# A change to a kernel

A Trainium2 kernel in Tile for eight cores. Each change is traced through the code before it is run; then its result is given, and at the end why.

## The inputs

From the reference program:

~~~python
kernel_name = 'mk_recurrent_d1_jaxref_r8_50cd53'
~~~

The reference program's inputs, by name, type and shape, before any split over the cores:

~~~text
L0_attn_hidden_states: bfloat16 [8, 512, 128]
L0_attn_Wq: bfloat16 [256, 128]
L0_attn_bq: bfloat16 [256]
L0_attn_Wk: bfloat16 [256, 128]
L0_attn_bk: bfloat16 [256]
L0_attn_Wv: bfloat16 [256, 128]
L0_attn_bv: bfloat16 [256]
L0_attn_Wo: bfloat16 [128, 256]
L0_attn_bo: bfloat16 [128]
L0_ffn_wq: bfloat16 [128, 128]
L0_ffn_wk: bfloat16 [128, 128]
L0_ffn_wv: bfloat16 [128, 128]
L0_ffn_wp: bfloat16 [128, 128]
L0_ffn_wo: bfloat16 [128, 128]
L0_ffn_ln1_g: bfloat16 [128]
L0_ffn_ln1_b: bfloat16 [128]
L0_ffn_ln2_g: bfloat16 [128]
L0_ffn_ln2_b: bfloat16 [128]
L0_ffn_sel_w: bfloat16 [128, 32]
L0_ffn_keys: bfloat16 [32, 128, 128]
L0_ffn_values: bfloat16 [32, 128, 128]
~~~

## The kernel

This version passes the check below.

~~~python
import numpy as np
import concourse.bass as bass
import concourse.tile as tile
from concourse import mybir
F32 = mybir.dt.float32
F16 = mybir.dt.float16
BF16 = mybir.dt.bfloat16
ALU = mybir.AluOpType
AF = mybir.ActivationFunctionType
AX = mybir.AxisListType
S, D, H, E = 512, 128, 16, 32
NF = 59
NKEEP = 54
R_Q = 2 * NF
R_M = R_Q + 8
SHIFT = 70.0
R_OK = 1e33
def input_shard_spec():
    return {"L0_attn_hidden_states": (("core_a", "core_b", "hbm"), None, None)}
def _tables():
    f = 1.0 / 10000.0 ** (np.arange(0, D, 2, dtype=np.float64) / D)
    low = f[NKEEP:]
    n = NF - NKEEP
    lo2, hi2 = low[-1] ** 2, low[0] ** 2
    th = np.cos((2 * np.arange(n) + 1) * np.pi / (2 * n))
    nodes2 = (lo2 + hi2) / 2 + (hi2 - lo2) / 2 * th
    nodes = np.sqrt(nodes2)
    L = np.ones((n, len(low)))
    for a in range(n):
        for c in range(n):
            if c != a:
                L[a] *= (low**2 - nodes2[c]) / (nodes2[a] - nodes2[c])
    fr = np.concatenate([f[:NKEEP], nodes])
    csin = np.zeros((NF, 64))
    ccos = np.zeros((NF, 64))
    csin[:NKEEP, :NKEEP] = ccos[:NKEEP, :NKEEP] = np.eye(NKEEP)
    ccos[NKEEP:, NKEEP:] = L
    csin[NKEEP:, NKEEP:] = L * low[None, :] / nodes[:, None]
    mg = np.zeros((128, 2, 128))
    mg[:64, 0, :NF] = csin.T
    mg[64:, 0, NF:R_Q] = ccos.T
    mg[64:, 1, :NF] = ccos.T
    mg[:64, 1, NF:R_Q] = -csin.T
    ident_q = np.zeros((128, 2, 128))
    for g in range(4):
        for d in range(8):
            ident_q[32 * g + d, 0, R_Q + d] = 1.0
    tok = (4 * np.arange(128)[None, :] + np.arange(4)[:, None]).reshape(-1)
    ang = fr[:, None] * tok[None, :]
    phi = np.zeros((128, S))
    phi[:NF], phi[NF:R_Q] = np.sin(ang), np.cos(ang)
    phi[R_M] = 1.0
    rc = np.zeros((128, S))
    rs = np.zeros((128, S))
    rc[:NF] = rc[NF:R_Q] = np.cos(ang)
    rs[:NF] = rs[NF:R_Q] = np.sin(ang)
    rc[R_Q : R_Q + 8] = 1.0
    rot = np.concatenate([np.stack([rc[:, 256 * h : 256 * h + 256], rs[:, 256 * h : 256 * h + 256]], 1) for h in (0, 1)], 1)
    return mg, ident_q, phi, rot
def kernel(tc, ins, outs):
    nc = tc.nc
    out = outs[0]
    mg, ident_q, phi, rot_np = _tables()
    mgf = mg.reshape(128, 256)
    mg_hi = mgf.astype(np.float16)
    mg_lo = (mgf - mg_hi.astype(np.float64)).astype(np.float16)
    c_16 = nc.inline_tensor(
        np.concatenate([np.eye(128), mg_hi, mg_lo, ident_q.reshape(128, 256)], axis=1).astype(np.float16), name="c_16"
    )
    c_id32 = nc.inline_tensor(np.eye(128).astype(np.float32), name="c_id32")
    c_rot = nc.inline_tensor(rot_np.astype(np.float32).reshape(128, 1024), name="c_rot")
    c_phi = nc.inline_tensor(phi.astype(np.float16), name="c_phi")
    A = lambda n: ins["L0_attn_" + n]
    W = lambda n: ins["L0_ffn_" + n]
    v, s, g, t = nc.vector, nc.scalar, nc.gpsimd, nc.tensor
    sc8 = float(1.0 / np.sqrt(8.0))
    sc128 = float(1.0 / np.sqrt(128.0))
    with (
        tc.sbuf_pool(name="const", bufs=1) as cp,
        tc.sbuf_pool(name="work", bufs=3) as wk,
        tc.sbuf_pool(name="pbuf", bufs=4) as pb,
        tc.sbuf_pool(name="fallback", bufs=1) as fb,
        tc.psum_pool(name="ps_a", bufs=2) as psa,
        tc.psum_pool(name="ps_st", bufs=2) as pst,
        tc.psum_pool(name="ps_m", bufs=1) as psm,
        tc.psum_pool(name="ps_s", bufs=1) as pss,
        tc.manual_schedule(engines={mybir.EngineType.PE, mybir.EngineType.DVE, mybir.EngineType.Activation, mybir.EngineType.Pool}),
    ):
        s.preload_act_table_set("natural_log_exp_and_others")
        x = cp.tile([128, 4, 128], BF16, name="x")
        nc.sync.dma_start(out=x[:], in_=A("hidden_states").rearrange("o (p f) d -> p (o f) d", f=4))
        wraw = {n: cp.tile([128, 128], BF16, name="raw_" + n) for n in ("wq", "wk", "wp", "wv", "wo")}
        s.dma_start(out=wraw["wp"][:], in_=W("wp")[:, :])
        c16 = cp.tile([128, 896], F16, name="c16")
        s.dma_start(out=c16[:], in_=c_16[:, :])
        id16 = c16[:, 0:128]
        for n in ("wk", "wq"):
            s.dma_start(out=wraw[n][:], in_=W(n)[:, :])
        vecs = cp.tile([128, 4], BF16, name="vecs")
        ld = nc.sync.dma_start
        for k, n in enumerate(("ln1_g", "ln1_b")):
            ld(out=vecs[:, k : k + 1], in_=W(n).rearrange("(p o) -> p o", o=1))
        id32t = cp.tile([128, 128], F32, name="id32")
        id32 = id32t[:]
        ld(out=id32, in_=c_id32[:, :])
        kst = [cp.tile([128, 4, S], F16, name=f"kst{q}") for q in range(4)]
        aw = cp.tile([128, 3, 2, 128], BF16, name="aw")
        for k, n in enumerate(("Wq", "Wk")):
            ld(out=aw[:, k], in_=A(n).rearrange("(h p) d -> p h d", h=2))
        abq = cp.tile([128, 2, 2], BF16, name="abq")
        ld(out=abq[:, 0, :], in_=A("bq").rearrange("(h p) -> p h", h=2))
        ld(out=kst[0][:], in_=c_phi[:, :].unsqueeze(1).to_broadcast([128, 4, S]))
        rot = cp.tile([128, 2, 2, 256], F32, name="rot")
        rv = c_rot[:, :].rearrange("p (h a b) -> p h a b", h=2, a=2)
        ld(out=rot[:, 0], in_=rv[:, 0])
        ld(out=wraw["wv"][:], in_=W("wv")[:, :])
        ld(out=aw[:, 2], in_=A("Wv").rearrange("(h p) d -> p h d", h=2))
        awo = cp.tile([128, 2, 128], BF16, name="awo")
        ld(out=awo[:], in_=A("Wo").rearrange("d (h e) -> d h e", h=2))
        ld(out=abq[:, 1, :], in_=A("bv").rearrange("(h p) -> p h", h=2))
        abo = cp.tile([1, 128], BF16, name="abo")
        ld(out=abo[:], in_=A("bo").rearrange("(o d) -> o d", o=1))
        mhalf = cp.tile([128, 4], F32, name="mhalf")
        g.memset(mhalf[:], -0.5)
        wpsp = cp.tile([128, 4, 4, 32], BF16, name="wpsp")
        v.memset(wpsp[:], 0.0)
        wsp = cp.tile([128, 4, 4, 32], F16, name="wsp")
        g.memset(wsp[:], 0.0)
        ones = cp.tile([1, 128], BF16, name="ones")
        g.memset(ones[:], 1.0)
        vaug = cp.tile([128, 4, H, 9], F16, name="vaug")
        g.memset(vaug[:], 1.0)
        w16 = cp.tile([128, 3, 128], F16, name="w16")
        idb = cp.tile([128, 128], BF16, name="idb")
        vecf = cp.tile([128, 4], F32, name="vecf")
        g.tensor_copy(wpsp[:, :, :, 0:8], wraw["wp"][:].rearrange("p (t g d) -> p t g d", t=4, g=4))
        g.tensor_copy(w16[:, 0, :], wraw["wk"][:])
        g.tensor_copy(wsp[:, :, :, 0:8], wraw["wq"][:].rearrange("p (t g d) -> p t g d", t=4, g=4))
        g.tensor_copy(idb[:], id16)
        dummy = cp.tile([128, 512], BF16, name="dummy")
        v.memset(dummy[:], 0.0)
        idle_ps = pst.tile([128, 512], F32, name="idle_ps", tag="st")
        def warm(k):
            for _ in range(k):
                t.matmul(idle_ps[:], dummy[:, 0:128], dummy[:], start=True, stop=True)
        warm(9)
        st6 = wk.tile([128, 4, 6], F32, name="st6")
        mv = cp.tile([128, 4, 2], F32, name="mv")
        for b in range(4):
            v.bn_stats(st6[:, b, :], x[:, b, :])
        for b in range(4):
            v.bn_aggr(mv[:, b, :], st6[:, b, :])
        r12 = cp.tile([128, 2, 4], F32, name="r12")
        v.tensor_scalar(r12[:, 1, :], mv[:, :, 1], 1.0 + 1e-5, 1e-10, op0=ALU.mult, op1=ALU.add)
        v.tensor_scalar(r12[:, 0, :], mv[:, :, 1], 1e-5, None, op0=ALU.add)
        g.tensor_tensor(r12[:], r12[:], mhalf[:].unsqueeze(1).to_broadcast([128, 2, 4]), op=ALU.pow)
        wg = cp.tile([128, 4, 2, 128], F16, name="wg")
        def build_wg(q, copy):
            ps = pss.tile([128, 256], F32, name="wg_ps", tag="s")
            w = wpsp[:, q].rearrange("p g d -> p (g d)")
            t.matmul(ps[:], id16, c16[:, 640:896], start=True, stop=False)
            t.matmul(ps[:], w, c16[:, 128:384], start=False, stop=False)
            t.matmul(ps[:], w, c16[:, 384:640], start=False, stop=True)
            copy(wg[:, q].rearrange("p a c -> p (a c)"), ps[:])
        z = cp.tile([128, 4, 128], F32, name="z")
        xn16 = cp.tile([128, 4, 128], F16, name="xn16")
        nmr = cp.tile([128, 4], F32, name="nmr")
        v.tensor_copy(vecf[:, 0:2], vecs[:, 0:2])
        x1h = cp.tile([128, S], F16, name="x1h")
        x1f = cp.tile([128, S], F32, name="x1f")
        x1l = cp.tile([128, S], F16, name="x1l")
        zt_ps = psm.tile([128, S], F32, name="zt_ps", tag="m")
        halves = (slice(0, 256), slice(256, 512))
        for b in range(4):
            v.tensor_scalar(z[:, b, :], x[:, b, :], mv[:, b, 0:1], r12[:, 1, b : b + 1], op0=ALU.subtract, op1=ALU.mult)
            t.transpose(zt_ps[:, 128 * b : 128 * (b + 1)], z[:, b, :], id32)
            if b % 2:
                c = halves[b // 2]
                s.activation(x1h[:, c], zt_ps[:, c], AF.Identity, scale=vecf[:, 0:1], bias=vecf[:, 1:2])
        for c in halves:
            v.tensor_scalar(x1f[:, c], zt_ps[:, c], vecf[:, 0:1], vecf[:, 1:2], op0=ALU.mult, op1=ALU.add)
        for c in halves:
            v.tensor_sub(x1l[:, c], x1f[:, c], x1h[:, c])
        v.scalar_tensor_tensor(nmr[:], mv[:, :, 0], -1.0, r12[:, 0, :], op0=ALU.mult, op1=ALU.mult)
        build_wg(0, s.copy)
        warm(3)
        def xn16_block(b):
            s.activation(xn16[:, b, :], x[:, b, :], AF.Identity, scale=r12[:, 0, b : b + 1], bias=nmr[:, b : b + 1])
        kt = cp.tile([128, S], F16, name="kt")
        qt = [cp.tile([128, S], F16, name=f"qt{q}") for q in range(4)]
        selw = cp.tile([128, E], BF16, name="selw")
        sel16 = cp.tile([128, E], F16, name="sel16")
        ktd = nc.dram_tensor("ktd", [128, S], F16, kind="Internal")
        def k_rows(q):
            if q == 0:
                for j in range(4):
                    ld(out=kst[q][R_Q : R_Q + 8, j, :], in_=kt[8 * j : 8 * j + 8, :])
                ld(out=ktd[:, :], in_=kt[:])
            else:
                ld(out=kst[q][R_Q : R_Q + 8, :, :], in_=ktd[32 * q : 32 * q + 32, :].rearrange("(j d) c -> d j c", d=8))
        def q_proj(q, c, eng, pool=psm, tag="m"):
            ps = pool.tile([128, c.stop - c.start], F32, name="q_ps", tag=tag)
            w = wsp[:, q].rearrange("p g d -> p (g d)")
            t.matmul(ps[:], w, x1h[:, c], start=True, stop=False)
            t.matmul(ps[:], w, x1l[:, c], start=False, stop=True)
            if eng is s:
                s.activation(qt[q][:, c], ps[:], AF.Copy)
            else:
                v.tensor_copy(qt[q][:, c], ps[:])
        q_proj(0, halves[0], v)
        kt_ps = psa.tile([128, S], F32, name="kt_ps", tag="a")
        t.matmul(kt_ps[:], w16[:, 0, :], x1h[:], start=True, stop=False)
        t.matmul(kt_ps[:], w16[:, 0, :], x1l[:], start=False, stop=True)
        s.activation(kt[:], kt_ps[:], AF.Copy)
        k_rows(0)
        for q in range(1, 4):
            ld(out=kst[q][:], in_=c_phi[:, :].unsqueeze(1).to_broadcast([128, 4, S]))
            k_rows(q)
        ld(out=rot[:, 1], in_=rv[:, 1])
        for k, n in enumerate(("ln2_g", "ln2_b")):
            ld(out=vecs[:, 2 + k : 3 + k], in_=W(n).rearrange("(p o) -> p o", o=1))
        ld(out=selw[:], in_=W("sel_w")[:, :])
        ld(out=wraw["wo"][:], in_=W("wo")[:, :])
        acc = cp.tile([128, 4, H, 8], F16, name="acc")
        pvs = cp.tile([128, 2, 4, 2, 4, 9], F32, name="pvs")
        U = [cp.tile([128, 2, 4, 256], F16, name=f"U{q}") for q in range(4)]
        xn = cp.tile([128, 4, 128], F32, name="xn")
        unit = lambda n: (n // 16, n % 16 // 4, n % 4)
        PT, NEGM = {}, {}
        small = None
        def build_u(n):
            hf, q, j0 = unit(n)
            cols = slice(256 * hf, 256 * hf + 256)
            gps = [psa.tile([128, 2, 256], F32, name="g_ps", tag="a") for _ in range(2)]
            for a in range(2):
                for k in range(2):
                    rows = slice(32 * (j0 + k), 32 * (j0 + k) + 8)
                    t.matmul(gps[k][:, a, :], wg[rows, q, a, :], qt[q][rows, cols], start=True, stop=True)
            for k in range(2):
                cs = wk.tile([128, 2, 256], F32, name="cs")
                v.tensor_mul(cs[:], gps[k][:], rot[:, hf])
                g.tensor_add(U[q][:, hf, j0 + k, :], cs[:, 0, :], cs[:, 1, :])
        def sample(n):
            hf, q, _ = unit(n)
            NEGM[n // 4] = wk.tile([128, 8], F32, name="negm")
            ps = psa.tile([128, 8, 64], F32, name="ss_ps", tag="a")
            for k in range(8):
                j, b = k // 2, k % 2
                t.matmul(
                    ps[:, k, :], U[q][0:R_M, hf, j, 128 * b : 128 * (b + 1)], kst[q][0:R_M, j, 0:128:2],
                    start=True, stop=True,
                )
            v.tensor_reduce(NEGM[n // 4][:], ps[:], axis=AX.X, op=ALU.max, negate=True)
        def max_row(n):
            hf, q, _ = unit(n)
            ps = psm.tile([8, 128], F32, name="mt_ps", tag="m")
            t.transpose(ps[:], NEGM[n // 4][:], id32)
            mt = wk.tile([8, 128], F16, name="mt")
            v.tensor_scalar(mt[:], ps[:], -SHIFT / sc8, None, op0=ALU.add)
            ld(out=U[q][R_M : R_M + 1, hf].rearrange("o h (b p) -> o (h b) p", b=2), in_=mt[:])
        def scores(n):
            hf, q, j = unit(n)
            ps = pst.tile([128, 4, 256], F32, name="st_ps", tag="st")
            for jb in range(4):
                t.matmul(
                    ps[:, jb, :], kst[q][0 : R_M + 1, j, 128 * jb : 128 * (jb + 1)], U[q][0 : R_M + 1, hf, j, :],
                    start=True, stop=True,
                )
            PT[n] = pb.tile([128, 4, 256], BF16, name="pt")
            s.activation(PT[n][:], ps[:], AF.Exp, scale=sc8)
        def pv_of(n):
            k = 72 * (n // 4 % 2)
            return small[:, k : k + 72].rearrange("p (b h d) -> p b h d", b=2, h=4)
        def values(n):
            hf, q, j = unit(n)
            pv = pv_of(n)
            for b in range(2):
                for jb in range(4):
                    t.matmul(
                        pv[:, b, j, :], PT[n][:, jb, 128 * b : 128 * (b + 1)], vaug[:, jb, 4 * q + j, :],
                        start=jb == 0, stop=jb == 3,
                    )
        def normalize(n):
            hf, q, _ = unit(n)
            v.tensor_copy(pvs[:, hf, q].rearrange("p b h d -> p (b h d)"), pv_of(n).rearrange("p b h d -> p (b h d)"))
            rc_ = wk.tile([128, 2, 4], F32, name="rc")
            v.reciprocal(rc_[:], pvs[:, hf, q, :, :, 8])
            g.tensor_mul(
                acc[:, 2 * hf : 2 * hf + 2, 4 * q : 4 * q + 4, :], pvs[:, hf, q, :, :, 0:8],
                rc_[:].unsqueeze(3).to_broadcast([128, 2, 4, 8]),
            )
        def unsafe(hf):
            mx = wk.tile([128, 1], F32, name="mx")
            v.tensor_reduce(mx[:], pvs[:, hf, :, :, :, 8].rearrange("p q b h -> p (q b) h"), axis=AX.XY, op=ALU.max)
            ps = psa.tile([1, 128], F32, name="mx_ps", tag="a")
            mc_ = wk.tile([128, 1], F32, name="mc_")
            v.tensor_scalar(mc_[:], mx[:], R_OK, None, op0=ALU.is_ge)
            t.transpose(ps[:], mc_[:], id32)
            fl = cp.tile([1, 1], mybir.dt.int32, name=f"fl{hf}")
            v.tensor_reduce(fl[:], ps[:], axis=AX.X, op=ALU.max)
            return fl
        def exact_if(hf, fl):
            flag = nc.values_load(fl[0:1, 0:1], min_val=0, max_val=1, skip_runtime_bounds_check_because="is_ge gives 0 or 1")
            with tc.If(flag > 0):
                for q in range(4):
                    with tc.For_i(0, 4, 1) as j:
                        uh = fb.tile([128, 256], F16, name="uh")
                        kh = fb.tile([128, S], F16, name="kh")
                        vh = fb.tile([128, 4, 9], F16, name="vh")
                        v.tensor_copy(uh[0:R_M], U[q][0:R_M, hf, bass.ds(j, 1), :].rearrange("p o i -> p (o i)"))
                        v.tensor_copy(kh[:], kst[q][:, bass.ds(j, 1), :].rearrange("p o i -> p (o i)"))
                        v.tensor_copy(vh[:], vaug[:, :, bass.ds(4 * q + j, 1), :].rearrange("p b o d -> p b (o d)"))
                        negm = fb.tile([128, 2], F32, name="negx")
                        for b in range(2):
                            ps = psa.tile([128, S], F32, name="sx_ps", tag="a")
                            t.matmul(ps[:], uh[0:R_M, 128 * b : 128 * (b + 1)], kh[0:R_M, :], start=True, stop=True)
                            v.tensor_reduce(negm[:, b : b + 1], ps[:], axis=AX.X, op=ALU.max, negate=True)
                        ps = psa.tile([2, 128], F32, name="mx2_ps", tag="a")
                        t.transpose(ps[:], negm[:], id32)
                        mt = fb.tile([2, 128], F16, name="mtx")
                        v.tensor_copy(mt[:], ps[:])
                        nc.sync.dma_start(out=uh[R_M : R_M + 1, :].rearrange("o (b p) -> o b p", b=2), in_=mt[:])
                        pt = fb.tile([128, 4, 256], BF16, name="ptx")
                        for c in range(2):
                            ps = psa.tile([128, 2, 256], F32, name="stx_ps", tag="a")
                            for k in range(2):
                                jb = 2 * c + k
                                t.matmul(ps[:, k, :], kh[0 : R_M + 1, 128 * jb : 128 * (jb + 1)], uh[0 : R_M + 1, :], start=True, stop=True)
                            s.activation(pt[:, 2 * c : 2 * c + 2, :], ps[:], AF.Exp, scale=sc8)
                        pv = psa.tile([128, 2, 9], F32, name="pvx", tag="a")
                        for b in range(2):
                            for jb in range(4):
                                t.matmul(pv[:, b, :], pt[:, jb, 128 * b : 128 * (b + 1)], vh[:, jb, :], start=jb == 0, stop=jb == 3)
                        rc_ = fb.tile([128, 2, 1], F32, name="rcx")
                        v.reciprocal(rc_[:], pv[:, :, 8:9])
                        ah = fb.tile([128, 2, 8], F16, name="ah")
                        v.tensor_mul(ah[:], pv[:, :, 0:8], rc_[:].to_broadcast([128, 2, 8]))
                        v.tensor_copy(acc[:, 2 * hf : 2 * hf + 2, bass.ds(4 * q + j, 1), :].rearrange("p b o d -> p b (o d)"), ah[:])
                for _ in project(hf, psa, "a", fb):
                    pass
        sout = cp.tile([128, 4, 128], F32, name="sout")
        def complex_attention():
            xt_ps = psm.tile([128, S], F16, name="xt_ps", tag="m")
            for b in range(4):
                t.transpose(xt_ps[:, 128 * b : 128 * (b + 1)], xn16[:, b, :], id16)
            xnt = cp.tile([128, S], F16, name="xnt")
            s.activation(xnt[:], xt_ps[:], AF.Copy)
            yield
            ps = psm.tile([128, 132], F32, name="mc_ps", tag="m")
            for h in range(2):
                t.matmul(ps[:, 0:128], aw[:, 0, h, :], aw[:, 1, h, :], start=h == 0, stop=h == 1)
            for h in range(2):
                t.matmul(ps[:, 128:129], aw[:, 1, h, :], abq[:, 0, h : h + 1], start=h == 0, stop=h == 1)
            mc = cp.tile([128, 128], F16, name="mc")
            s.activation(mc[:], ps[:, 0:128], AF.Copy)
            cb = cp.tile([128, 1], F32, name="cb")
            s.activation(cb[:], ps[:, 128:129], AF.Copy)
            yield
            ps = psm.tile([128, S], F32, name="tt_ps", tag="m")
            t.matmul(ps[:], mc[:], xnt[:], start=True, stop=True)
            tt = cp.tile([128, S], F16, name="tt")
            s.activation(tt[:], ps[:], AF.Identity, bias=cb[:, 0:1])
            yield
            ps = psm.tile([128, 2, 128], BF16, name="wot_ps", tag="m")
            for h in range(2):
                t.transpose(ps[:, h, :], awo[:, h, :], idb[:])
            wot = cp.tile([128, 2, 128], BF16, name="wot")
            s.activation(wot[:], ps[:], AF.Copy)
            yield
            ps = psm.tile([128, 128], F32, name="nc_ps", tag="m")
            for h in range(2):
                t.matmul(ps[:], aw[:, 2, h, :], wot[:, h, :], start=h == 0, stop=h == 1)
            ncw = cp.tile([128, 128], F16, name="ncw")
            s.activation(ncw[:], ps[:], AF.Copy)
            ps = psm.tile([1, 128], F32, name="bo_ps", tag="m")
            for h in range(2):
                t.matmul(ps[:], abq[:, 1, h : h + 1], wot[:, h, :], start=h == 0, stop=False)
            t.matmul(ps[:], ones[0:1, 0:1], abo[:], start=False, stop=True)
            bor = cp.tile([1, 128], F16, name="bor")
            s.activation(bor[:], ps[:], AF.Copy)
            yield
            ps = psm.tile([128, 4, 128], F32, name="vo_ps", tag="m")
            for b in range(4):
                t.matmul(ps[:, b, :], xnt[:, 128 * b : 128 * (b + 1)], ncw[:], start=True, stop=False)
                t.matmul(ps[:, b, :], ones[:], bor[:], start=False, stop=True)
            vo = cp.tile([128, 4, 128], F16, name="vo")
            s.activation(vo[:], ps[:], AF.Copy)
            yield
            nm = cp.tile([128, 4], F32, name="nm")
            csum = cp.tile([128, 4], F32, name="csum")
            pc = cp.tile([128, 4, S], BF16, name="pc")
            for b in range(4):
                ps = psm.tile([128, S], F32, name="sc_ps", tag="m")
                t.matmul(ps[:], tt[:, 128 * b : 128 * (b + 1)], xnt[:], start=True, stop=True)
                nmc = wk.tile([128, 1], F32, name="nmc")
                v.tensor_reduce(nmc[:], ps[:], axis=AX.X, op=ALU.max, negate=True)
                v.tensor_scalar(nm[:, b : b + 1], nmc[:], sc128, None, op0=ALU.mult)
                s.activation(pc[:, b, :], ps[:], AF.Exp, scale=sc128, bias=nm[:, b : b + 1], accum_out=csum[:, b : b + 1])
                yield
            pct = cp.tile([128, 4, S], BF16, name="pct")
            for jj in range(2):
                ps = psm.tile([128, 2, S], BF16, name="pct_ps", tag="m")
                for k in range(2):
                    for b in range(4):
                        jb = 2 * jj + k
                        t.transpose(ps[:, k, 128 * b : 128 * (b + 1)], pc[:, b, 128 * jb : 128 * (jb + 1)], idb[:])
                (s.copy if jj else v.tensor_copy)(pct[:, 2 * jj : 2 * jj + 2, :], ps[:])
                yield
            ps = psm.tile([128, 4, 128], F32, name="so_ps", tag="m")
            for b in range(4):
                for jb in range(4):
                    t.matmul(ps[:, b, :], pct[:, jb, 128 * b : 128 * (b + 1)], vo[:, jb, :], start=jb == 0, stop=jb == 3)
            yield
            rs_ = cp.tile([128, 4], F32, name="rs_")
            v.reciprocal(rs_[:], csum[:])
            v.tensor_mul(sout[:], ps[:], rs_[:].unsqueeze(2).to_broadcast([128, 4, 128]))
        src = cp.tile([128, 4, 128], F32, name="src")
        gbc = [cp.tile([128, E, 256], F16, name=f"gbc{hf}") for hf in range(2)]
        x2 = [cp.tile([128, 256], F16, name=f"x2_{hf}") for hf in range(2)]
        gds = [nc.dram_tensor(f"gd{hf}", [E, 256], F16, kind="Internal") for hf in range(2)]
        def project(hf, pool, tag, wk=wk):
            bs = slice(2 * hf, 2 * hf + 2)
            ps = pool.tile([128, 256], F16, name="at_ps", tag=tag)
            for b in range(2):
                t.transpose(ps[:, 128 * b : 128 * (b + 1)], acc[:, 2 * hf + b].rearrange("p h d -> p (h d)"), id16)
            at = wk.tile([128, 256], F16, name="at")
            v.tensor_copy(at[:], ps[:])
            yield
            ps = pool.tile([128, 2, 128], F32, name="wo_ps", tag=tag)
            for b in range(2):
                t.matmul(ps[:, b, :], at[:, 128 * b : 128 * (b + 1)], w16[:, 2, :], start=True, stop=True)
            v.tensor_add(src[:, bs], ps[:], xn[:, bs])
            st2 = wk.tile([128, 2, 6], F32, name="st2")
            mv2 = wk.tile([128, 2, 2], F32, name="mv2")
            for b in range(2):
                v.bn_stats(st2[:, b, :], src[:, 2 * hf + b, :])
            for b in range(2):
                v.bn_aggr(mv2[:, b, :], st2[:, b, :])
            r3 = wk.tile([128, 2], F32, name="r3")
            v.tensor_scalar(r3[:], mv2[:, :, 1], 1e-5, None, op0=ALU.add)
            g.tensor_tensor(r3[:], r3[:], mhalf[:, 0:2], op=ALU.pow)
            yield
            z2 = wk.tile([128, 2, 128], F32, name="z2")
            for b in range(2):
                v.tensor_scalar(z2[:, b, :], src[:, 2 * hf + b, :], mv2[:, b, 0:1], r3[:, b : b + 1], op0=ALU.subtract, op1=ALU.mult)
            yield
            yield
            ps = pool.tile([128, 256], F32, name="z2_ps", tag=tag)
            for b in range(2):
                t.transpose(ps[:, 128 * b : 128 * (b + 1)], z2[:, b, :], id32)
            v.tensor_scalar(x2[hf][:], ps[:], vecf[:, 2:3], vecf[:, 3:4], op0=ALU.mult, op1=ALU.add)
            yield
            lg_ps = pool.tile([128, 2, E], F32, name="lg_ps", tag=tag)
            for b in range(2):
                t.matmul(lg_ps[:, b, :], x2[hf][:, 128 * b : 128 * (b + 1)], sel16[:], start=True, stop=True)
            lg = wk.tile([128, 2, E], F32, name="lg")
            v.tensor_copy(lg[:], lg_ps[:])
            ex = wk.tile([128, 2, E], F32, name="ex")
            v.tensor_scalar(ex[:], lg[:], -80.0, None, op0=ALU.max)
            s.activation(ex[:], ex[:], AF.Exp, scale=-1.0)
            yield
            top = wk.tile([128, 2, 8], F32, name="top")
            for b in range(2):
                v.max(top[:, b, :], lg[:, b, :])
            v.tensor_scalar(ex[:], ex[:], 1.0, None, op0=ALU.add)
            v.reciprocal(ex[:], ex[:])
            gate = wk.tile([128, 2, E], F16, name="gate")
            for b in range(2):
                v.scalar_tensor_tensor(gate[:, b, :], lg[:, b, :], top[:, b, 3:4], ex[:, b, :], op0=ALU.is_ge, op1=ALU.mult)
            yield
            yield
            gt_ps = pool.tile([E, 256], F16, name="gt_ps", tag=tag)
            for b in range(2):
                t.transpose(gt_ps[:, 128 * b : 128 * (b + 1)], gate[:, b, :], id16)
            gt = wk.tile([E, 256], F16, name="gt")
            v.tensor_copy(gt[:], gt_ps[:])
            gd = gds[hf]
            nc.sync.dma_start(out=gd[:, :], in_=gt[:])
            for q in range(4):
                sl = slice(8 * q, 8 * q + 8)
                nc.sync.dma_start(out=gbc[hf][:, sl, :], in_=gd[sl, :].unsqueeze(0).to_broadcast([128, 8, 256]))
        mine = [cp.tile([128, 256], BF16, name=f"mine{hf}") for hf in range(2)]
        keys = cp.tile([128, E, 128], BF16, name="keys")
        vals = cp.tile([128, E, 128], BF16, name="vals")
        def load_experts():
            for q in range(8):
                sl = slice(4 * q, 4 * q + 4)
                ld(out=keys[:, sl, :], in_=W("keys")[sl].rearrange("e d h -> d e h"))
                ld(out=vals[:, sl, :], in_=W("values")[sl].rearrange("e h d -> h e d"))
        def experts(hf, kinds, pool, tag):
            per = E // len(kinds)
            y_ps = psm.tile([128, 2, 128], F32, name="y_ps", tag="m")
            late = None
            def second(i, hg):
                for k in range(per):
                    e = per * i + k
                    for b in range(2):
                        t.matmul(
                            y_ps[:, b, :], hg[:, k, 128 * b : 128 * (b + 1)], vals[:, e, :],
                            start=(e == 0 and b == 0), stop=(e == E - 1), skip_group_check=True,
                        )
            for i, kind in enumerate(kinds):
                ps = pool.tile([128, per, 256], F32, name="h_ps", tag=tag)
                hg = pb.tile([128, per, 256], F16, name="hg")
                gb = gbc[hf][:, per * i : per * i + per, :]
                for k in range(per):
                    t.matmul(ps[:, k, :], keys[:, per * i + k, :], x2[hf][:], start=True, stop=True)
                if kind == "D":
                    v.scalar_tensor_tensor(hg[:], ps[:], 0.0, gb, op0=ALU.max, op1=ALU.mult)
                else:
                    hr = pb.tile([128, per, 256], F16, name="hr")
                    s.activation(hr[:], ps[:], AF.Relu)
                    (v if kind == "A" else g).tensor_mul(hg[:], hr[:], gb)
                if late:
                    second(*late)
                late = (i, hg)
                yield
            second(*late)
            bs = slice(2 * hf, 2 * hf + 2)
            ff = wk.tile([128, 2, 128], F32, name="ff")
            v.tensor_add(ff[:], y_ps[:], src[:, bs])
            sg_ = wk.tile([128, 2, 128], F32, name="sg_")
            v.tensor_scalar(sg_[:], ff[:], -80.0, None, op0=ALU.max)
            s.activation(sg_[:], sg_[:], AF.Exp, scale=-1.0)
            v.tensor_mul(ff[:], ff[:], sout[:, bs])
            v.tensor_scalar(sg_[:], sg_[:], 1.0, None, op0=ALU.add)
            v.reciprocal(sg_[:], sg_[:])
            v.tensor_mul(ff[:], ff[:], sg_[:])
            v.tensor_add(mine[hf][:].rearrange("p (f d) -> p f d", f=2), ff[:], x[:, bs])
            yield
        done = object()
        step = lambda it: next(it, done)
        def drain(it):
            while step(it) is not done:
                pass
        cx = complex_attention()
        LEAD = 10
        pj0, pj1 = project(0, psm, "m"), project(1, pss, "s")
        full = slice(0, S)
        build_u(0)
        q_proj(1, full, s)
        build_wg(1, s.copy)
        warm(3)
        build_u(2)
        warm(2)
        q_proj(2, full, s)
        build_wg(2, s.copy)
        for b in range(4):
            xn16_block(b)
        g.tensor_copy(w16[:, 1, :], wraw["wv"][:])
        build_u(4)
        q_proj(3, full, s)
        build_wg(3, s.copy)
        warm(2)
        sample(3)
        small = pss.tile([128, 512], F32, name="small", tag="s")
        step(cx)
        warm(2)
        build_u(6)
        max_row(3)
        step(cx)
        warm(2)
        step(cx)
        build_u(8)
        q_proj(0, halves[1], s)
        v_ps = psm.tile([128, 4, 128], F32, name="v_ps", tag="m")
        for b in range(4):
            t.matmul(v_ps[:, b, :], x1h[:, 128 * b : 128 * (b + 1)], w16[:, 1, :], start=True, stop=True)
        s.activation(vaug[:, :, :, 0:8], v_ps[:].rearrange("p b (h d) -> p b h d", d=8), AF.Copy)
        warm(2)
        step(cx)
        warm(2)
        ex0 = None
        fl = [None, None]
        for n in range(-1, 33):
            if n + 1 < 32:
                scores(n + 1)
            if n >= 1:
                values(n - 1)
                if n % 4 == 0:
                    normalize(n - 1)
            m = n + LEAD
            if m % 4 == 1 and 5 < m < 37:
                sample(m - 2)
            if m % 4 == 2 and m < 38:
                max_row(m - 3)
            if m % 2 == 0 and m < 32:
                build_u(m)
            if n < 1 or n % 2 == 1 and n < 17:
                step(cx)
            if n == 4:
                for b in range(4):
                    g.tensor_scalar(xn[:, b, :], x[:, b, :], mv[:, b, 0:1], r12[:, 0, b : b + 1], op0=ALU.subtract, op1=ALU.mult)
                v.tensor_copy(vecf[:, 2:4], vecs[:, 2:4])
                g.tensor_copy(w16[:, 2, :], wraw["wo"][:])
                g.tensor_copy(sel16[:], selw[:])
                load_experts()
            if n == 17:
                fl[0] = unsafe(0)
            if 17 <= n < 27:
                step(pj0)
            if n == 27:
                drain(pj0)
                exact_if(0, fl[0])
                ex0 = experts(0, "DDDADADADADADADA", psa, "a")
            if n >= 30:
                step(ex0)
        drain(cx)
        fl[1] = unsafe(1)
        while step(pj1) is not done:
            step(ex0)
            step(ex0)
        drain(ex0)
        exact_if(1, fl[1])
        drain(experts(1, "DAPDADAP", pst, "st"))
        every = [cp.tile([128, 8, 256], BF16, name=f"every{hf}") for hf in range(2)]
        ov = out.rearrange("r (p f) d -> p r f d", p=128)
        with tc.collective(replica_groups=[list(range(8))], shared_outs=[every[0][:], every[1][:]], sems=2) as cc:
            for hf in range(2):
                inc = cc.remote_dma_broadcast_einops(every[hf][:], mine[hf][:], remote_sem=cc.sems[hf], repeat="R p f -> S p R f")
                cc.wait_inc(cc.sems[hf], inc, acquire=[every[hf][:]])
                nc.sync.dma_start(
                    out=ov[:, :, 2 * hf : 2 * hf + 2, :].rearrange("p r f d -> p r (f d)"), in_=every[hf][:]
                )
~~~

## The check

Each version is built for the chip and then run in the instruction-level simulator with its race detector on. The run must end, and the outputs must be finite and agree with the reference within bounds. A version can fail by a data race, a semaphore race, a deadlock, NaN or inf, wrong values, a read of memory that it has not written, or a refusal by the build. The simulator fills memory that was never written with NaN and refuses most reads of bytes that still belong to an earlier tile. Tile gives a tile its slot at its first write; tiles of one tag take their slots in the order in which the code first writes them, while other ready work may be reordered; a deadlock over slots is found when the kernel is built.

## Change 1, to the kernel above

~~~diff
--- before.py
+++ after.py
@@ -120,7 +120,10 @@
         ld(out=abq[:, 1, :], in_=A("bv").rearrange("(h p) -> p h", h=2))
         abo = cp.tile([1, 128], BF16, name="abo")
         ld(out=abo[:], in_=A("bo").rearrange("(o d) -> o d", o=1))
-        mhalf = cp.tile([128, 4], F32, name="mhalf")
+        epst = cp.tile([128, 2], F32, name="epst")
+        v.memset(epst[:, 0:1], 1e-5)
+        v.memset(epst[:, 1:2], 1e-10)
+        mhalf = cp.tile([128, 2], F32, name="mhalf")
         g.memset(mhalf[:], -0.5)
         wpsp = cp.tile([128, 4, 4, 32], BF16, name="wpsp")
         v.memset(wpsp[:], 0.0)
@@ -151,9 +154,9 @@
         for b in range(4):
             v.bn_aggr(mv[:, b, :], st6[:, b, :])
         r12 = cp.tile([128, 2, 4], F32, name="r12")
-        v.tensor_scalar(r12[:, 1, :], mv[:, :, 1], 1.0 + 1e-5, 1e-10, op0=ALU.mult, op1=ALU.add)
-        v.tensor_scalar(r12[:, 0, :], mv[:, :, 1], 1e-5, None, op0=ALU.add)
-        g.tensor_tensor(r12[:], r12[:], mhalf[:].unsqueeze(1).to_broadcast([128, 2, 4]), op=ALU.pow)
+        for k in (1, 0):
+            s.activation(r12[:, k, :], mv[:, :, 1], AF.Ln, bias=epst[:, k : k + 1], scale=(1.0, 1.0 + 1e-5)[k])
+            s.activation(r12[:, k, :], r12[:, k, :], AF.Exp, scale=-0.5)
         wg = cp.tile([128, 4, 2, 128], F16, name="wg")
         def build_wg(q, copy):
             ps = pss.tile([128, 256], F32, name="wg_ps", tag="s")
@@ -226,7 +229,7 @@
         U = [cp.tile([128, 2, 4, 256], F16, name=f"U{q}") for q in range(4)]
         xn = cp.tile([128, 4, 128], F32, name="xn")
         unit = lambda n: (n // 16, n % 16 // 4, n % 4)
-        PT, NEGM = {}, {}
+        PT, NEGM, SS = {}, {}, {}
         small = None
         def build_u(n):
             hf, q, j0 = unit(n)
@@ -242,8 +245,8 @@
                 g.tensor_add(U[q][:, hf, j0 + k, :], cs[:, 0, :], cs[:, 1, :])
         def sample(n):
             hf, q, _ = unit(n)
+            SS[n // 4] = ps = psa.tile([128, 8, 64], F32, name="ss_ps", tag="a")
             NEGM[n // 4] = wk.tile([128, 8], F32, name="negm")
-            ps = psa.tile([128, 8, 64], F32, name="ss_ps", tag="a")
             for k in range(8):
                 j, b = k // 2, k % 2
                 t.matmul(
@@ -253,10 +256,10 @@
             v.tensor_reduce(NEGM[n // 4][:], ps[:], axis=AX.X, op=ALU.max, negate=True)
         def max_row(n):
             hf, q, _ = unit(n)
-            ps = psm.tile([8, 128], F32, name="mt_ps", tag="m")
-            t.transpose(ps[:], NEGM[n // 4][:], id32)
+            ps = SS[n // 4][0:8, 0:2, :].rearrange("p a b -> p (a b)")
+            t.transpose(ps, NEGM[n // 4][:], id32)
             mt = wk.tile([8, 128], F16, name="mt")
-            v.tensor_scalar(mt[:], ps[:], -SHIFT / sc8, None, op0=ALU.add)
+            v.tensor_scalar(mt[:], ps, -SHIFT / sc8, None, op0=ALU.add)
             ld(out=U[q][R_M : R_M + 1, hf].rearrange("o h (b p) -> o (h b) p", b=2), in_=mt[:])
         def scores(n):
             hf, q, j = unit(n)
@@ -438,7 +441,7 @@
                 v.bn_aggr(mv2[:, b, :], st2[:, b, :])
             r3 = wk.tile([128, 2], F32, name="r3")
             v.tensor_scalar(r3[:], mv2[:, :, 1], 1e-5, None, op0=ALU.add)
-            g.tensor_tensor(r3[:], r3[:], mhalf[:, 0:2], op=ALU.pow)
+            g.tensor_tensor(r3[:], r3[:], mhalf[:], op=ALU.pow)
             yield
             z2 = wk.tile([128, 2, 128], F32, name="z2")
             for b in range(2):
@@ -573,17 +576,17 @@
         ex0 = None
         fl = [None, None]
         for n in range(-1, 33):
+            m = n + LEAD
+            if m % 4 == 2 and m < 38:
+                max_row(m - 3)
             if n + 1 < 32:
                 scores(n + 1)
+            if m % 4 == 1 and 5 < m < 37:
+                sample(m - 2)
             if n >= 1:
                 values(n - 1)
                 if n % 4 == 0:
                     normalize(n - 1)
-            m = n + LEAD
-            if m % 4 == 1 and 5 < m < 37:
-                sample(m - 2)
-            if m % 4 == 2 and m < 38:
-                max_row(m - 3)
             if m % 2 == 0 and m < 32:
                 build_u(m)
             if n < 1 or n % 2 == 1 and n < 17:
~~~

### Trace

1. Hunks in the diff's order.
 - `epst` [128,2] F32 is added, with two VectorE memsets. `mhalf` shrinks from [128,4] to [128,2].
 - `r12` is now made by two ScalarE passes per row (`AF.Ln`, then `AF.Exp`) instead of two VectorE operations and a GpSimd `pow`.
 - A dict `SS` is added.
 - `sample` stores its PSUM tile `ss_ps` (pool `psa`, tag "a", two slots) in `SS`.
 - `max_row` no longer takes an `mt_ps` tile from `psm` tag "m". It transposes into `SS[n // 4][0:8, 0:2, :]` and reads that.
 - `r3` uses `mhalf[:]` whole.
 - In the main loop `max_row` moves ahead of `scores`, and `sample` moves ahead of `values`. The code before the loop is untouched.

2. `epst` and `r12`. `v.memset(epst[:, 0:1], 1e-5)` and `v.memset(epst[:, 1:2], 1e-10)` write both columns before any read. For k=1 the bias is 1e-10 and the scale 1.00001; for k=0 the bias is 1e-5 and the scale 1.0. These are the old constants in their old rows. Then exp(-0.5·ln(v)) is v to the power -0.5. The in-place `Exp` reads what `Ln` wrote on the same tile, and Tile tracks that dependency. The pointer bias is [128,1] F32 in SBUF, a form the Trainium skill's ScalarE page allows. `natural_log_exp_and_others` is preloaded, and that set holds both functions. Positive variance plus epsilon keeps `Ln` finite. Table error is far below F16 rounding for the k=0 row; the k=1 row feeds `z`, where a relative error of some 1e-5 scales x1 slightly. Nothing printed makes that large.

3. `mhalf`. Its remaining reader is `g.tensor_tensor(r3[:], r3[:], mhalf[:], op=ALU.pow)`, where `r3` is [128,2] and `mhalf` is [128,2]. Shapes agree, and no other reader of the [128,4] form remains, since the r12 `pow` line is deleted.

4. Is the new `max_row` view legal? `SS[...][0:8, 0:2, :]` is 2×64 = 128 contiguous F32 columns on 8 partitions, starting at partition 0. The transpose of `NEGM` [128,8] gives [8,128], so it fits. The same bytes were read by `v.tensor_reduce(NEGM[n // 4][:], ps[:], ...)`; the transpose reads `NEGM`, which that reduce writes, so it comes after. The transpose restarts the bank, and no later reader wants the sampled scores. The data is right.

5. Lifetime of `ss_ps`. Formerly its last accessor was the reduce inside `sample`. Now the last accessors are the transpose and the `v.tensor_scalar(mt[:], ps, ...)` inside `max_row`. The slot stays taken from the first matmul of `sample` until that `max_row`. The question is which other first writes of tag "a" fall between them. `psa` has `bufs=2`, and each "a" tile here fits one 2 KiB bank: `g_ps` is 2·256·4 = 2048 bytes, `ss_ps` 8·64·4 = 2048.

6. Loop trips. `sample(m - 2)` runs when m%4==1.
 - At n=-1, m=9, so `sample(7)` runs. m is odd, so `build_u` does not. `step(cx)` uses tag "m".
 - At n=0, m=10, and `max_row(7)` is first, before `scores(1)` and before `build_u(10)`. No "a" tile is first written between them.
 - Middle: n=11, m=21, `sample(19)`; n=12, m=22, `max_row(19)` first. The same holds.
 - Last: n=23, m=33, `sample(31)`; n=24, m=34, `max_row(31)`. `pj0`, stepped at n=23, takes its PSUM tiles from `psm` tag "m". `unsafe(0)` at n=17 takes an "a" tile, but `sample(23)` at n=15 was closed by `max_row(23)` at n=16.
 Every pair inside the loop is free of intervening "a" tiles.

7. The pair before the loop remains. The lines are `sample(3)`, `small = pss.tile(...)`, `step(cx)`, `warm(2)`, `build_u(6)`, `max_row(3)`. So `build_u(6)` lies between `sample(3)` and `max_row(3)`.

8. Slots by hand. `build_u(4)` uses both slots, and its readers `v.tensor_mul(cs[:], gps[k][:], rot[:, hf])` free them. `sample(3)` writes `ss_ps` into one, say slot 0, held until `max_row(3)`. In `build_u(6)` the inner loop is `for a in range(2): for k in range(2): t.matmul(gps[k][:, a, :], ...)`. The first matmul opens `gps[0]` in slot 1. The second matmul opens `gps[1]` and needs a slot. `gps[0]` cannot be freed: its a=1 half is the third matmul, and its reader follows all four. `ss_ps` cannot be freed before `t.transpose(ps, NEGM[n // 4][:], id32)` and the read of that result in `max_row(3)`.

9. Could the transpose pass ahead of the second matmul? Its inputs `NEGM[0]` and `id32` are ready without `build_u(6)`, so data alone would allow it. But `tc.manual_schedule(engines={mybir.EngineType.PE, mybir.EngineType.DVE, ...})` lists the tensor engine, which by its name keeps that engine's instructions in written order. The second matmul of `build_u(6)` waits for a slot that an instruction behind it on the same queue must release. That closes a cycle. The old version had none: `ss_ps` was freed by the DVE reduce, which lies before `build_u(6)`.

10. Remaining places. Dropping `mt_ps` from tag "m" only relieves that single slot. `so_ps`, held across n=13 to n=15, meets no new "m" tile. `mt` and `NEGM` stay in `wk` with three slots; one `negm` is live at a time. `values(n - 1)` after `sample` uses `small`, another tag.

11. Weighing. The arithmetic, shapes and loop order hold. The one fault found is the two-slot "a" cycle before the loop, independent of timing while the tensor engine keeps the written order, and met when slots are assigned. The residual doubt is whether the scheduler may hoist the `max_row(3)` transpose. The forecast is a deadlock over slots found at build.

Verdict before the run: it deadlocks (chance of passing: 10 in 100).

### Result

The version deadlocked.

~~~text
concourse.bass_interp.DeadlockException: Deadlock detected!
Tile g_ps_381 (needed by I-383, InstMatmult from kernel.py::241) is waiting for a slot of tag 'a' of pool 'ps_a' (bufs=2); all of that tag's slots are held by g_ps_380, ss_ps_359.
If the tiles on a line above must be live at the same time, raise bufs= for their tag or give some of them another tag.
Core 0, ins I-384, InstMatmult from kernel.py::241 deadlocked waiting for instruction I-383, InstMatmult from kernel.py::241 to start in instruction I-384
Core 0, ins I-385, InstMatmult from kernel.py::241 deadlocked waiting for instruction I-383, InstMatmult from kernel.py::241 to start in instruction I-385
Core 0, ins I-387, InstTensorTensor from kernel.py::244 deadlocked waiting for instruction I-384, InstMatmult from kernel.py::241 to complete in instruction I-387
Core 0, ins I-388, InstTensorTensor from kernel.py::245 deadlocked waiting for instruction I-387, InstTensorTensor from kernel.py::244 to complete in instruction I-388
Core 0, ins I-390, InstTensorTensor from kernel.py::244 deadlocked waiting for instruction I-383, InstMatmult from kernel.py::241 to complete in instruction I-390
Core 0, ins I-390, InstTensorTensor from kernel.py::244 deadlocked waiting for instruction I-387, InstTensorTensor from kernel.py::244 to start in instruction I-390
Core 0, ins I-391, InstTensorTensor from kernel.py::245 deadlocked waiting for instruction I-390, InstTensorTensor from kernel.py::244 to complete in instruction I-391
Core 0, ins I-391, InstTensorTensor from kernel.py::245 deadlocked waiting for instruction I-38
~~~

## Trying a fix

Steps 7 to 9 found this fault. The message matches: I-383, a matmul of line 241, needs `g_ps_381` while `g_ps_380` and `ss_ps_359` hold both slots of tag 'a' in `ps_a`. A repair must queue `max_row(3)` before `build_u(6)`; a third bank would exceed PSUM.

~~~diff
--- before.py
+++ after.py
@@ -560,6 +560,6 @@
         step(cx)
         warm(2)
+        max_row(3)
         build_u(6)
-        max_row(3)
         step(cx)
         warm(2)
~~~

The transpose and its reader now precede `build_u(6)`, so `ss_ps` can leave its slot before two new `g_ps` tiles are written. The row goes to `U[0]`, already built by `build_u(0)` and `build_u(2)`, while `build_u(6)` writes `U[1]`, so nothing overwrites it. Inside the loop each sampled tile is closed before another tile of tag "a". The remaining risk is the `Ln` and `Exp` arithmetic, hidden so far by the deadlock, near expert ties; it looks small. Chance of passing: 88 in 100.

The patched version passed the check.

The run confirms that the reordered start-up code builds and that the outputs stay within bounds, the `Ln` and `Exp` rows included; it was not run on a chip. The patch cures the fault and keeps all of change 1. Directly after the first `step(cx)`, the one ahead of `build_u(6)`, would serve as another place for `max_row(3)`. The "must" in the text before the run is too strong: moving `sample(3)` behind `build_u(6)`, with `max_row(3)` after it and ahead of `build_u(8)`, or giving the transpose its own tile of tag "m" again, would also break the cycle. Neither was run on change 1.

## Why change 1 failed

Two slots serve tag "a", and a slot is free only after the last use of its tile. A release that needs a PE instruction written behind the matmul that waits for the slot, here the transpose, cannot come first, since `tc.manual_schedule` holds PE in written order. The rule comes from `bufs=2`, the schedule and the message. Before the change, the reduce in `sample(3)` was the tile's last use. The build stops while the instructions are being ordered, so no program exists and nothing reaches a chip.

The trace in hindsight. The forecast was right. Steps 7 to 9 decided it, and they hold. Step 9 rested partly on a guess, that `tc.manual_schedule` keeps the listed engines in written order "by its name"; the message bears it out, since the build did not place the transpose ahead of the waiting matmul. That also settles the doubt in step 11 about hoisting. Step 6's claim that the pairs inside the loop are safe is supported by the patched version, which leaves the loop as change 1 wrote it. The same run supports step 2 on the arithmetic. Step 1's sentence that the code before the loop is untouched is too wide: the diff edits the `mhalf` and `r12` lines there, and only the order of the `sample`, `build_u` and `max_row` calls stayed. No second fault showed.

To carry over. When a change moves the last use of a pool tile later, list every first write of the same tag between the tile's first write and its new last use, in the start-up code as well as the loop, and count the live tiles against `bufs` under the fixed engine order.
